# A change to a kernel

A Trainium2 kernel in raw Bass. Each change is traced through the code before it is run; then its result is given, and at the end why.

## The inputs

From the reference program:

~~~python
kernel_name = 'mk_seq_postln_d1_jaxref_r4_cb6094'
_drawn_inputs = setup_inputs
def setup_inputs(seed: int=0):
    np.random.seed(seed)
    _w = jnp.asarray
    def _L0_attn_setup():
        import jax, jax.numpy as jnp
        import numpy as np
        B, T, D = (4, 1024, 256)
        def _rmsnorm(y, w):
            return y * jax.lax.rsqrt(jnp.mean(y * y, axis=-1, keepdims=True) + 1e-06) * w
        key = jax.random.key(seed)
        ks = jax.random.split(key, 6)
        std = np.sqrt(2.0 / D).astype(np.float32)
        return {'x': jax.random.normal(ks[0], (B, T, D), dtype=jnp.float32), 'Wr': jax.random.normal(ks[1], (D, D), dtype=jnp.float32) * std, 'Wk': jax.random.normal(ks[2], (D, D), dtype=jnp.float32) * std, 'Wv': jax.random.normal(ks[3], (D, D), dtype=jnp.float32) * std, 'Wo': jax.random.normal(ks[4], (D, D), dtype=jnp.float32) * std, 'decay': jnp.ones((D,), dtype=jnp.float32) * 0.99, 'ln_w': jnp.ones((D,), dtype=jnp.float32)}
    _L0_attn_in = _L0_attn_setup()
    def _L0_ffn_setup():
        import jax, jax.numpy as jnp
        import numpy as np
        def _binarize(w):
            alpha = jax.lax.stop_gradient(jnp.mean(jnp.abs(w), axis=1, keepdims=True))
            bw = alpha * jnp.sign(w)
            return w + jax.lax.stop_gradient(bw - w)
        key = jax.random.key(seed)
        k1, k2, k3, k4, k5 = jax.random.split(key, 5)
        D, H = (256, 1024)
        x = jax.random.normal(k1, (64, 196, D), dtype=jnp.float32)
        w1 = jax.random.normal(k2, (H, D), dtype=jnp.float32) * 0.02
        b1 = jax.random.normal(k3, (H,), dtype=jnp.float32) * 0.02
        w2 = jax.random.normal(k4, (D, H), dtype=jnp.float32) * 0.02
        b2 = jax.random.normal(k5, (D,), dtype=jnp.float32) * 0.02
        return {'x': x, 'w1': w1, 'b1': b1, 'w2': w2, 'b2': b2}
    _L0_ffn_in = _L0_ffn_setup()
    _d = {'L0_attn_x': _L0_attn_in['x'], 'L0_attn_Wr': _L0_attn_in['Wr'], 'L0_attn_Wk': _L0_attn_in['Wk'], 'L0_attn_Wv': _L0_attn_in['Wv'], 'L0_attn_Wo': _L0_attn_in['Wo'], 'L0_attn_decay': _L0_attn_in['decay'], 'L0_attn_ln_w': _L0_attn_in['ln_w'], 'L0_ffn_w1': _L0_ffn_in['w1'], 'L0_ffn_b1': _L0_ffn_in['b1'], 'L0_ffn_w2': _L0_ffn_in['w2'], 'L0_ffn_b2': _L0_ffn_in['b2']}
    _x0 = _d['L0_attn_x']
    _d['L0_attn_x'] = jax.random.normal(jax.random.fold_in(jax.random.key(seed), 1), (8, 2048, 256), dtype=_x0.dtype)
    del _x0
    return _d
def setup_inputs(seed=0):
    import zlib
    import numpy as np
    out = dict(_drawn_inputs(seed))
    spreads = {'L0_attn_decay': (0.9900000095367432, 0.2), 'L0_attn_ln_w': (1.0, 0.2)}
    factors = {'L0_ffn_b1': 8.0, 'L0_ffn_b2': 2.923}
    for name, (base, spread) in spreads.items():
        noise = np.random.default_rng([zlib.crc32(name.encode()), seed]).standard_normal(out[name].shape)
        drawn = base * np.exp(spread * noise) if base else spread * noise
        out[name] = jnp.asarray(drawn.astype(out[name].dtype))
    for name, factor in factors.items():
        out[name] = (out[name] * factor).astype(out[name].dtype)
    return out
~~~

## The kernel

This version passes the check below. Parts that the changes do not touch are left out, as marked.

~~~python
import concourse.bass as bass
from concourse import mybir
from contextlib import ExitStack
P = 128
def postln_layer_kernel(nc, x, Wr, Wk, Wv, Wo, decay, ln_w, w1, b1, w2, b2, out):
    fp32, fp16, bf16 = mybir.dt.float32, mybir.dt.float16, mybir.dt.bfloat16
    ALU, ACT, AX = mybir.AluOpType, mybir.ActivationFunctionType, mybir.AxisListType
    B, T, D = x.shape
    H = w1.shape[0]
    CH = 512
    CPB = T // CH
    NCH = B * CPB
    TT = CH // P
    DC = D // P
    HC = H // P
# ... lines 16 to 27 left out
    with ctx:
        def sb(name, shape, dt=fp32):
            return ctx.enter_context(nc.sbuf_tensor(name, shape, dt))
        def sem(name):
            return ctx.enter_context(nc.semaphore(name))
# ... lines 33 to 46 left out
        alpha2_row = sb("alpha2_row", [P, TT // 2, D])
# ... lines 48 to 55 left out
        w1_in = sb("w1_in", [P, HC, D])
        w2_in = sb("w2_in", [P, DC, H])
        w1_sgn = sb("w1_sgn", [P, HC, D], fp16)
# ... lines 59 to 74 left out
        x_hi, x_lo = x_t[:, 0], x_t[:, 1]
# ... lines 76 to 89 left out
        ms = sb("ms", [P, TT])
# ... lines 91 to 100 left out
        x1_st = sb("x1_st", [P, 2, TT, D], fp16)
        x1_t = sb("x1_t", [P, 2, TT, DC, P], fp16)
        x1_hi, x1_lo = x1_t[:, 0], x1_t[:, 1]
        hid = sb("hid", [P, HC, CH])
# ... lines 105 to 110 left out
        z_neg = sb("z_neg", [P, TT])
        z_shift = sb("z_shift", [P, TT])
        warm = sb("warm", [P, 1])
        neg_one = sb("neg_one", [P, 1])
# ... lines 115 to 122 stand in the diff
        ps_s = ctx.enter_context(nc.psum_tensor("ps_s", [P, CH], fp32))
        f1_bank = [ps_f[:, 0, :], ps_f[:, 1, :], ps_r[:, 2, :]]
        NF = len(f1_bank)
        proj_bank = [ps_o[:, 0, :], ps_o[:, 1, :], ps_f[:, 0, :]]
# ... lines 127 to 133 stand in the diff
        ps_womax = ps_f[:, 0, 0:2]
        ps_arow = ps_s[:, CH - D:CH]
        w_max_16 = w_max[:, :].bitcast(bf16)[:, 1::2]
        s_proj_in = [sem(f"proj_in_s{n}") for n in range(3)]
        s_wo_in, s_w1_in, s_w2_in = (sem(n) for n in ("wo_in_s", "w1_in_s", "w2_in_s"))
        s_decay_in, s_lnw_in, s_b1_in, s_b2_in = (sem(n) for n in ("decay_in_s", "lnw_in_s", "b1_in_s", "b2_in_s"))
        s_zeroed, s_ident, s_const = sem("zeroed_s"), sem("ident_s"), sem("const_s")
        s_wmax, s_wsum = sem("wmax_s"), sem("wsum_s")
        s_setup_pe, s_setup_ev, s_setup_v, s_setup_a = (sem(n) for n in ("setup_pe", "setup_ev", "setup_v", "setup_a"))
        s_sgn, s_sgn2, s_ready = sem("sgn_s"), sem("sgn2_s"), sem("weights_ready_s")
        s_w1T, s_w2T = sem("w1T_s"), sem("w2T_s")
        s_winv, s_wscl, s_proj_hi, s_alpha = sem("winv_s"), sem("wscl_s"), sem("proj_hi_s"), sem("alpha_s")
        s_clip = sem("clip_s")
        s_lnw, s_wo_hi = sem("lnw_s"), sem("wo_hi_s")
        s_passed = [sem("passed_pool_s"), sem("passed_dve_s")]
        s_x_in = [sem(f"x_in_s{n}") for n in range(CPB)]
        s_xscl, s_xun = sem("xscl_s"), sem("xun_s")
        s_xtmp = sem("xtmp_s")
        s_tx, s_xh, s_xl, s_xt = sem("tx_s"), sem("xh_s"), sem("xl_s"), sem("xt_s")
        s_proj, s_r, s_kg, s_kvg = sem("proj_s"), sem("r_s"), sem("kg_s"), sem("kvg_s")
        s_scan, s_y, s_ysq, s_ysqs = sem("scan_s"), sem("y_s"), sem("ysq_s"), sem("ysqs_s")
        s_yq, s_yq2, s_yscl, s_yinv2, s_yh, s_yl = (sem(n) for n in (
            "yq_s", "yq2_s", "yscl_s", "yinv2_s", "yh_s", "yl_s"))
        s_bounds, s_xbounds = sem("bounds_s"), sem("xbounds_s")
        s_sums, s_root = sem("sums_s"), sem("root_s")
        s_o, s_ms, s_rms, s_u = sem("o_s"), sem("ms_s"), sem("rms_s"), sem("u_s")
        s_ust, s_umv, s_uve, s_urstd = sem("ust_s"), sem("umv_s"), sem("uve_s"), sem("urstd_s")
        s_x1, s_t1, s_x1h, s_x1l, s_x1t = sem("x1_s"), sem("t1_s"), sem("x1h_s"), sem("x1l_s"), sem("x1t_s")
        s_hh_odd = sem("hh_odd_s")
        s_issued = sem("issued_s")
# ... lines 164 to 170 stand in the diff
        s_zneg, s_zshift = sem("zneg_s"), sem("zshift_s")
        s_stored = [sem(f"stored_s{n}") for n in range(CPB)]
        def stand_alone(eng):
            eng.sem_inc(s_passed[eng is nc.vector], 1)
        def steps_of(eng, prologue, step):
            prologue()
            with eng.Fori(0, B - 1) as b:
                for j in range(CPB):
                    step(b * CPB + j, b, j, NCH)
            for j in range(CPB):
                step((B - 1) * CPB + j, B - 1, j, CPB - j)
# ... lines 182 to 185 left out
        def tile_groups(left):
            n = HC // 2 if left > 2 else 1
            return [slice(h, h + n) for h in range(0, HC, n)]
        POOL_TILES = [1, 3]
        ACT_TILES = [h for h in range(HC) if h not in POOL_TILES]
        pairs = [slice(h, h + 2) for h in range(0, HC, 2)]
        block = ctx.enter_context(nc.Block())
        @block.sync
        def _(sp):
# ... lines 195 to 207 left out
            sp.dma_start(w1_in[:, :, :], w1.rearrange("(c p) d -> p c d", p=P)).then_inc(s_w1_in, 16)
            sp.dma_start(w2_in[:, :, :], w2.rearrange("(c p) h -> p c h", p=P)).then_inc(s_w2_in, 16)
# ... lines 210 to 212 left out
            sp.dma_start(b2_row[:, :, :], b2.rearrange("(o n d) -> o n d", o=1, n=1).to_broadcast(
                [P, TT, D])).then_inc(s_b2_in, 16)
            load(3, 0, 3)
            sp.wait_ge(s_sgn, 1)
            sp.dma_start(w1T[:, :, :, :].rearrange("p hc dc t -> p (hc dc) t"),
                         w1_sgn[:, :, :].rearrange("p hc d -> p (hc d)"), transpose=True).then_inc(s_w1T, 16)
# ... lines 219 to 224 left out
            def step(i, b, j, left):
# ... lines 226 to 228 left out
                if left > 2:
# ... lines 230 to 232 left out
                    transpose(x1_t, x1_st).then_inc(s_x1t, 16)
# ... lines 234 to 243 left out
            for n in range(CPB):
                sp.wait_ge(s_stored[n], 16 + 16 * B + (16 if n == CPB - 1 else 0))
        @block.tensor
        def _(pe):
# ... lines 248 to 253 left out
            def TX(c, b, j, first=False, slot=0):
                if not first:
                    pe.wait_ge(s_kg, DC * c)
                    pe.wait_ge(s_kvg, DC * c)
                pe.wait_ge(s_x_in[j], 16 * b + 16)
                transposes(x_bank[slot][:, 0:DC, :], x_in[j], c).then_inc(s_tx, 1)
            def R(c, first, looped=True, ecs=range(DC), slot=0, ms=range(3)):
# ... lines 261 to 264 left out
                for ec in ecs:
                    for m in ms:
                        if m == 0 and (ec or slot):
                            pe.wait_ge(s_kg, DC * c + ec)
                        if m == 1 and (ec or slot):
                            pe.wait_ge(s_kvg, DC * c + ec)
                        if m == 2 and (ec or not first):
                            pe.wait_ge(s_r, DC * c + ec)
                        if m == 2 and not ec and looped:
                            pe.wait_ge(s_gelu, HC * c - 2 * HC + 6)
# ... lines 275 to 290 left out
            def O(c, k, last_chunk=False):
                dst = o_last if last_chunk else o_tok
                if k < 2:
                    pe.wait_ge(s_ysqs, c + 1)
# ... lines 295 to 320 left out
            def T1(c, j, first):
                pe.wait_ge(s_x1, TT * c + TT)
                if not first:
                    pe.wait_ge(s_gelu, HC * c)
                transposes(ps_f[:, :, :], res[j], c).then_inc(s_t1, 1)
            def F1(c, left, tiles=range(HC), moved=False, gates=2, sums_of=None):
# ... lines 327 to 330 left out
                for hc in tiles:
                    if hc == 0 and moved:
                        pe.wait_ge(s_gelu, HC * c)
                    if hc == NF - 1:
                        pe.wait_ge(s_r, DC * c + DC * min(left, gates))
                    if hc >= NF:
                        pe.wait_ge(s_gelu, HC * c + hc - NF + 1)
                    if sums_of is not None:
                        pe.wait_ge(s_ysqs, sums_of + 1)
                        pe.wait_ge(s_yq, sums_of + 1)
                        if left > 3:
                            pe.wait_ge(s_xtmp, sums_of + 3)
# ... lines 343 to 351 left out
            def sum_xbound(c):
                pe.wait_ge(s_xsq, c + 1)
                nc.tensor.matmul(ps_bounds[:, DC:DC + 1], ones_16[:, :], bounds_16[:, DC:DC + 1], start=True,
                                 stop=True).then_inc(s_xbounds, 1)
            def sum_bounds(c, left):
# ... lines 357 to 361 left out
                if left > 3:
                    pe.wait_ge(s_xtmp, c + 2)
                nc.tensor.matmul(ps_bounds[:, 0:n], ones_16[:, :], bounds_16[:, 0:n], start=True,
                                 stop=True).then_inc(s_bounds, 1)
            def sum_wmax(dst, m, n, maxima):
                pe.wait_ge(s_wmax, maxima)
                nc.tensor.matmul(dst, ones_16[:, :], w_max_16[:, m:m + n], start=True,
                                 stop=True).then_inc(s_wsum, 1)
            def F2(c, left, pieces):
# ... lines 371 to 375 left out
                for tiles, hcs in pieces:
                    for hc in hcs:
                        if tiles[0] == 0:
                            pe.wait_ge(s_hl, HC * c + hc + 1)
# ... lines 380 to 386 left out
            def F2_last(c):
                pe.wait_ge(s_zmul, 2 * c)
                for hc in range(HC):
                    pe.wait_ge(s_hl, HC * c + hc + 1)
# ... lines 391 to 416 left out
            def prologue():
# ... lines 418 to 420 left out
                for n in range(3):
                    proj_transposes(n)
                    if n == 0:
                        pe.wait_ge(s_xtmp, 1)
                        sum_wmax(ps_wmax[:, 0:1], 0, 1, 1)
                    if n == 1:
                        pe.wait_ge(s_wscl, 1)
                        sum_wmax(ps_wmax[:, 1:2], 1, 1, 2)
                for n in range(TT):
                    nc.tensor.transpose(ps_f[:, 1, 0:P], ident[:, :], ident[:, :])
                R(0, True, looped=False, ecs=(0,), ms=(0,))
                pe.wait_ge(s_wscl, 2)
                sum_wmax(ps_wmax[:, 2:3], 2, 1, 3)
                R(0, True, looped=False, ecs=(0,), ms=(1,))
                pe.wait_ge(s_wscl, 3)
                sum_xbound(1)
                R(0, True, looped=False, ecs=(0,), ms=(2,))
                wo_transposes()
# ... lines 439 to 469 stand in the diff
                if left > 2:
                    F2(i, left, [((0, 2), range(0, HC))] + odd)
                elif left > 1:
                    F2(i, left, [((0, 2), range(0, 2))])
                    T1(i + 1, (j + 1) % CPB, False)
# ... lines 475 to 477 left out
                if left > 1:
                    F1(i + 1, left - 1, range(0, 2), left > 2)
                if left > 2:
                    pe.wait_ge(s_ms, i + 2)
                    sum_bounds(i + 2, left)
                    F1(i + 1, left - 1, range(2, 3), True)
# ... lines 484 to 488 left out
                    if left > 3:
                        R(i + 3, False)
                elif left > 1:
                    F1(i + 1, left - 1, range(2, HC))
            steps_of(pe, prologue, step)
        @block.scalar
        def _(act):
            def xh(c, j, slot=0):
                act.wait_ge(s_tx, c + 1)
                act.wait_ge(s_xscl, c + 1)
                nc.scalar.activation(flat(x_split[slot][0]), banks(x_bank[slot][:, 0:DC, :]), ACT.Copy,
                                     scale=x_scl[:, j, 0:1]).then_inc(s_xh, 1)
            def r_gates(c, j, ecs=range(DC)):
                act.wait_ge(s_xun, c + 1)
                for ec in ecs:
# ... lines 504 to 515 stand in the diff
                act.wait_ge(s_xscl, c + 1)
                act.wait_ge(s_xt, 16 * c - 32)
                nc.scalar.activation(x_st[:, 0], x_in[j][:, :, :], ACT.Copy,
                                     scale=x_scl[:, j, 0:1]).then_inc(s_xh, 1)
            def x1h_rows(c, j):
                act.wait_ge(s_x1, TT * c + TT)
                act.wait_ge(s_x1t, 16 * c)
                nc.scalar.activation(x1_st[:, 0], res[j][:, :, :], ACT.Copy, scale=X1S).then_inc(s_x1h, 1)
            def x1h(c, nth):
                act.wait_ge(s_t1, nth)
                nc.scalar.activation(flat(x1_hi), banks(ps_f[:, :, :]), ACT.Copy, scale=X1S).then_inc(s_x1h, 1)
            def gelu(c, tiles=range(HC)):
                for hc in tiles:
                    act.wait_ge(s_f1, HC * c + hc + 1)
                    nc.scalar.activation(hid[:, hc, :], f1_bank[hc % NF], ACT.Gelu,
                                         bias=b1c[:, hc:hc + 1],
                                         scale=f1_scale[:, hc:hc + 1]).then_inc(s_gelu, 1)
# ... lines 533 to 539 stand in the diff
                nc.scalar.activation(x_sq[:, :, :], x_in[j][:, :, :], ACT.Square,
                                     accum_out=bounds[:, DC:DC + 1]).then_inc(s_xsq, 1)
            def norm1(c, b, j):
                act.wait_ge(s_ushift, c)
                act.wait_ge(s_stored[j], 16 * b + 16)
                for tt in range(TT):
                    nc.scalar.activation(res[j][:, tt, :], u[:, tt, :], ACT.Identity, bias=u_shift[:, tt:tt + 1],
                                         scale=u_rstd[:, tt:tt + 1]).then_inc(s_x1, 1)
# ... lines 548 to 558 left out
            def hh(c, part):
                act.wait_ge(s_gelu, HC * c + part.stop)
                nc.scalar.activation(hid_hi[:, part, :], hid[:, part, :], ACT.Copy,
                                     scale=hid_scale[:, :]).then_inc(s_hh, part.stop - part.start)
# ... lines 563 to 569 left out
            act.wait_ge(s_setup_v, 1)
# ... lines 571 to 577 left out
            def clip_table(n):
                cols = slice(n * CH, (n + 1) * CH)
                for dc in range(DC):
                    nc.scalar.activation(clip_g[:, dc, cols], steps[:, cols], ACT.Exp, bias=log_clip[:, :],
                                         scale=dec_c[:, 2, dc:dc + 1]).then_inc(s_setup_a, 1)
            def wo_split_hi():
                act.wait_ge(s_setup_pe, 4)
                act.wait_ge(s_lnw, 1)
                for dc in range(DC):
                    nc.scalar.activation(wo_hi[:, dc, :], ps_f[:, 1, dc * D:(dc + 1) * D], ACT.Copy,
                                         scale=lnw_scl[:, dc:dc + 1]).then_inc(s_wo_hi, 1)
            def signs(src, dst, landed, done_s):
                act.wait_ge(landed, 16)
                nc.scalar.activation(dst[:, :, :], src[:, :, :], ACT.Sign).then_inc(done_s, 1)
# ... lines 592 to 608 stand in the diff
                act.wait_ge(s_setup_a, 2)
                act.wait_ge(s_const, 1)
                clip_table(0)
# ... lines 612 to 646 stand in the diff
                norm1(i + 1, b + (j + 1) // CPB, (j + 1) % CPB)
                x1h_rows(i + 1, (j + 1) % CPB)
                r_gates(i + 2, (j + 2) % CPB, (1,))
                if left > 3:
                    xh_rows(i + 3, (j + 3) % CPB)
            def step(i, b, j, left):
                if left == 2:
                    x1h(i + 1, 2)
                if left > 2:
                    ysq(i + 2, (0,))
                    if left > 4:
                        xsq(i + 4, b + 1, j, looped=True)
                    ysq(i + 2, (1,))
# ... lines 660 to 683 left out
        def _(dve):
            def xl(c, j, slot=0):
                dve.wait_ge(s_xh, c + 1)
                nc.vector.scalar_tensor_tensor(out=flat(x_split[slot][1]), in0=banks(x_bank[slot][:, 0:DC, :]),
                                               scalar=x_scl[:, j, 0:1], in1=flat(x_split[slot][0]), op0=ALU.mult,
                                               op1=ALU.subtract).then_inc(s_xl, 1)
            def take_xbound(c, j):
                dve.wait_ge(s_xbounds, c + 1)
                nc.vector.tensor_scalar(x_scl[:, j, 1:2], ps_bounds[:, DC:DC + 1], TINY, 1.0 / TOP ** 2, ALU.max,
                                        ALU.mult).then_inc(s_xtmp, 1)
            def take_bounds(c, xj=None):
                dve.wait_ge(s_bounds, c + 1)
                nc.vector.tensor_reduce(y_q[:, 0:1], ps_bounds[:, 0:DC], AX.X, ALU.add).then_inc(s_yq, 1)
                if xj is not None:
                    nc.vector.tensor_scalar(x_scl[:, xj, 1:2], ps_bounds[:, DC:DC + 1], TINY, 1.0 / TOP ** 2, ALU.max,
                                            ALU.mult).then_inc(s_xtmp, 1)
# ... lines 700 to 702 left out
            def kvs(c, j, ec, between=None):
                dve.wait_ge(s_xun, c + 1)
                dve.wait_ge(s_proj, 6 * c + 3 * ec + 1)
                nc.vector.scalar_tensor_tensor(out=k_sb[:, ec, :], in0=ps_r[:, 0, :], scalar=x_scl[:, j, 2:3],
                                               in1=clip_g[:, ec, j * CH:(j + 1) * CH], op0=ALU.mult,
                                               op1=ALU.mult).then_inc(s_kg, 1)
                if between is not None:
                    between()
                dve.wait_ge(s_proj, 6 * c + 3 * ec + 2)
                dve.wait_ge(s_kg, DC * c + ec + 1)
# ... lines 713 to 719 stand in the diff
                nc.vector.tensor_tensor_scan(state[j % 2][:, ec, :], decay_f[:, ec, :], kvg[:, ec, :], first,
                                             ALU.mult, ALU.add).then_inc(s_scan, 1)
                dve.wait_ge(s_scan, 2 * c + ec + 1)
# ... lines 723 to 729 stand in the diff
                                               op1=ALU.subtract).then_inc(s_yl, 1)
            def mean_sq(c):
                dve.wait_ge(s_sums, c + 1)
                nc.vector.tensor_scalar(ms[:, :], ps_s[:, 0:TT], 1.0 / D, 4.0 * EPS_RMS, ALU.mult,
                                        ALU.add).then_inc(s_ms, 1)
            def residual1(c, j, src=o_tok, first=False):
                dve.wait_ge(s_rms, c + 1)
                if not first:
# ... lines 738 to 744 left out
            def ustats(c):
                for tt in range(TT):
                    dve.wait_ge(s_u, TT * c + tt + 1)
                    nc.vector.bn_stats(u_st[:, tt, :], u[:, tt, :]).then_inc(s_ust, 1)
                dve.wait_ge(s_ust, TT * c + TT)
                stand_alone(dve)
                for tt in range(TT):
                    nc.vector.bn_aggr(u_mv[:, tt, :], u_st[:, tt, :]).then_inc(s_umv, 1)
            def norm1(c, b, j):
                dve.wait_ge(s_urstd, c + 1)
                dve.wait_ge(s_stored[j], 16 * b + 16)
                for tt in range(TT):
                    nc.vector.tensor_scalar(res[j][:, tt, :], u[:, tt, :], u_mv[:, tt, 0:1], u_rstd[:, tt:tt + 1],
                                            ALU.subtract, ALU.mult).then_inc(s_x1, 1)
# ... lines 759 to 762 left out
            def x1l_rows(c, j):
                dve.wait_ge(s_x1h, c + 1)
                nc.vector.scalar_tensor_tensor(out=x1_st[:, 1], in0=res[j][:, :, :], scalar=X1S,
                                               in1=x1_st[:, 0], op0=ALU.mult, op1=ALU.subtract).then_inc(s_x1l, 1)
            def x1l(c):
                dve.wait_ge(s_x1h, c + 1)
# ... lines 769 to 781 stand in the diff
            def zmul(c, halves):
                for half in halves:
                    dve.wait_ge(s_f2, 2 * c + half + 1)
                    nc.vector.tensor_tensor(z_t[:, 2 * half:2 * half + 2, :], o_tok[:, 2 * half:2 * half + 2, :],
                                            alpha2_row[:, :, :], ALU.mult).then_inc(s_zmul, 1)
# ... lines 787 to 790 left out
            def diagonal():
                dve.wait_ge(s_hidden, 1)
# ... lines 793 to 795 left out
            def z_last(c, j):
                dve.wait_ge(s_x1b, 16 * c + 16)
                dve.wait_ge(s_zneg, c)
                for tt in range(TT):
                    dve.wait_ge(s_f2, 2 * c + tt + 1)
                    nc.vector.tensor_tensor(z_t[:, tt, :], z_bank[tt], alpha2_row[:, 0, :], ALU.mult).then_inc(s_zmul, 1)
# ... lines 802 to 818 left out
            chain = sem("dve_setup_chain")
# ... lines 820 to 840 left out
            nc.vector.tensor_scalar_max(dec_c[:, 1, :], dec_c[:, 1, :], CLIP_DEC).then_inc(s_setup_v, 1)
# ... lines 842 to 853 left out
            def wo_maxima():
                dve.wait_ge(s_wo_in, 16)
                dve.wait_ge(s_lnw_in, 16)
                nc.vector.tensor_reduce(w_max[:, 3:4], wo_in[:, :, :], AX.XY, ALU.max,
                                        apply_absolute_value=True).then_inc(s_wmax, 1)
                nc.vector.tensor_reduce(w_max[:, 4:5], lnw_c[:, :], AX.X, ALU.max,
                                        apply_absolute_value=True).then_inc(s_wmax, 1)
            def wo_scale():
                dve.wait_ge(s_wsum, 4)
                link(nc.vector.tensor_scalar_max(w_max[:, 3:5], ps_womax, TINY_ROOT))
                link(nc.vector.tensor_scalar(w_max[:, 3:4], w_max[:, 3:4], w_max[:, 4:5], 1.0 / TOP, ALU.mult,
                                             ALU.mult))
                nc.vector.tensor_copy(wo_inv[:, :], w_max[:, 3:4])
                link(nc.vector.reciprocal(w_scl[:, 3:4], w_max[:, 3:4]))
                nc.vector.tensor_scalar(lnw_scl[:, :], lnw_c[:, :], w_scl[:, 3:4], None, ALU.mult).then_inc(s_lnw, 1)
            def wo_split_lo():
                dve.wait_ge(s_wo_hi, DC)
                for dc in range(DC):
                    last = nc.vector.scalar_tensor_tensor(out=wo_lo[:, dc, :], in0=ps_f[:, 1, dc * D:(dc + 1) * D],
                                                          scalar=lnw_scl[:, dc:dc + 1], in1=wo_hi[:, dc, :],
                                                          op0=ALU.mult, op1=ALU.subtract)
                last.then_inc(s_setup_v, 1)
            def hidden_bound():
                dve.wait_ge(s_alpha, HC)
                dve.wait_ge(s_b1_in, 16)
                link(nc.vector.scalar_tensor_tensor(out=hid_bound[:, 0, :], in0=b1c[:, :], scalar=-1.0,
                                                    in1=b1c[:, :], op0=ALU.mult, op1=ALU.max))
                link(nc.vector.tensor_tensor(hid_bound[:, 1, :], hid_bound[:, 0, :], alpha1[:, :], ALU.add))
                nc.vector.tensor_reduce(w_max[:, 5:6], hid_bound[:, 1, :], AX.X, ALU.max).then_inc(s_wmax, 1)
# ... lines 883 to 958 stand in the diff
                    zmul(i, (0,))
                if left > 2:
                    take_bounds(i + 2, j if left > 4 else None)
# ... lines 962 to 964 left out
                if left > 2:
                    yl(i + 2)
# ... lines 967 to 978 left out
        def _(pool):
            def scales(c, j):
                pool.wait_ge(s_xtmp, c + 1)
                nc.gpsimd.tensor_tensor(x_scl[:, j, 0:1], x_scl[:, j, 1:2], neg_half[:, 0:1], ALU.pow).then_inc(s_xscl, 1)
            def unscales(c, j):
                pool.wait_ge(s_xscl, c + 1)
                nc.gpsimd.tensor_tensor(x_root[:, :], x_scl[:, j, 0:1], x_scl[:, j, 1:2], ALU.mult).then_inc(s_xroot, 1)
                pool.wait_ge(s_xroot, c + 1)
                nc.gpsimd.tensor_tensor(x_scl[:, j, 2:5], w_inv[:, :],
                                        x_root[:, :].to_broadcast([P, 3]), ALU.mult).then_inc(s_xun, 1)
# ... lines 989 to 1000 left out
            def ysqs(c):
                pool.wait_ge(s_ysq, 2 * c + 2)
                nc.gpsimd.tensor_tensor(y_sqs[:, :], y_sq[:, 0, :], y_sq[:, 1, :], ALU.add).then_inc(s_ysqs, 1)
            def root_rms(c):
                pool.wait_ge(s_ms, c + 1)
                nc.gpsimd.tensor_tensor(root[:, :], ms[:, :], neg_half[:, :], ALU.pow).then_inc(s_root, 1)
# ... lines 1007 to 1010 left out
            def root_u(c, shifted=False):
# ... lines 1012 to 1021 left out
            def hh_odd(c, part):
                pool.wait_ge(s_gelu, HC * c + part.stop)
                nc.gpsimd.tensor_scalar(hid_hi[:, part, :], hid[:, part, :], hid_scale[:, :], 1.0, ALU.mult,
                                        ALU.mult).then_inc(s_hh_odd, 1)
# ... lines 1026 to 1066 left out
            pool.wait_ge(s_setup_v, 1)
# ... lines 1068 to 1070 left out
            scales(0, 0)
            pool.wait_ge(s_winv, 1)
            unscales(0, 0)
            def clip_min(n):
                for dc in range(DC):
                    pool.wait_ge(s_setup_a, 3 + DC * n + dc)
                    nc.gpsimd.tensor_scalar(clip_g[:, dc, n * CH:(n + 1) * CH], clip_g[:, dc, n * CH:(n + 1) * CH],
                                            1.0, 1.0, ALU.min, ALU.mult).then_inc(s_clip, 1)
            def prologue():
                clip_min(0)
                scales(1, 1)
                unscales(1, 1)
# ... lines 1083 to 1105 stand in the diff
                if left > 2:
                    ysqs(i + 2)
                    y_scale(i + 2)
                    y_unscale(i + 2)
                if left > 2:
                    root_rms(i + 2)
                if left in (2, 3):
                    for h in POOL_TILES:
                        hh_odd(i + 1, slice(h, h + 1))
                if left > 4:
                    scales(i + 4, j)
                    unscales(i + 4, j)
                if left > 1:
                    root_z(i)
# ... lines 1120 to 1125 stand in the diff
_OUTS = [((8, 2048, 256), 'float32')]
def kernel(**inputs):
    import numpy as _np
    import concourse.bacc as _bacc
# ... lines 1130 to 1144 left out
~~~

## The check

Each version is built for the chip and then run in the instruction-level simulator with its race detector on. The run must end, and the outputs must be finite and agree with the reference within bounds. A version can fail by a data race, a semaphore race, a deadlock, NaN or inf, wrong values, a read of memory that it has not written, or a refusal by the build. The simulator fills memory that was never written with NaN and refuses most reads of bytes that still belong to an earlier tile.

## Change 1, to the kernel above

~~~diff
--- before.py
+++ after.py
@@ -115,8 +115,8 @@
         neg_half = sb("neg_half", [P, TT])
         halves = sb("halves", [P, 2])
         z_t = w1_in[:, 0:TT, :]
-        abs_w1 = hid[:, 0:HC // 2, :].rearrange("p a (b d) -> p (a b) d", d=D)
-        abs_w2 = hid[:, HC // 2:HC, :].rearrange("p (c a) t -> p c (a t)", c=DC)
+        y_second = x1_st[:, :, :, :].rearrange("p s tt d -> p (s tt d)").bitcast(fp32).rearrange(
+            "p (c t) -> p c t", c=DC)
         ps_o = ctx.enter_context(nc.psum_tensor("ps_o", [P, 2, CH], fp32))
         ps_f = ctx.enter_context(nc.psum_tensor("ps_f", [P, 2, CH], fp32))
         ps_r = ctx.enter_context(nc.psum_tensor("ps_r", [P, 3, CH], fp32))
@@ -127,7 +127,7 @@
         o_tok = ps_o[:, :, :].rearrange("p a (b d) -> p (a b) d", d=D)
         z_bank = [t[:, n, 0:D] for t in (ps_o, ps_r) for n in range(2)]
         o_last = ps_r[:, 0:2, :].rearrange("p a (b d) -> p (a b) d", d=D)
-        x_bank, x_split = [ps_r, ps_o], [(x_hi, x_lo), (x1_hi, x1_lo)]
+        x_bank, x_split = [ps_r, ps_o, ps_f], [(x_hi, x_lo), (x1_hi, x1_lo), (x_hi, x_lo)]
         ps_bounds = ps_s[:, TT:TT + DC + 1]
         bounds_16 = bounds[:, :].bitcast(bf16)[:, 1::2]
         ps_wmax = ps_s[:, TT + DC + 1:TT + DC + 7]
@@ -164,7 +164,7 @@
         s_f1, s_gelu, s_hh, s_hl = sem("f1_s"), sem("gelu_s"), sem("hh_s"), sem("hl_s")
         s_f2, s_zmul, s_x1b, s_zadd = sem("f2_s"), sem("zmul_s"), sem("x1b_s"), sem("zadd_s")
         s_diag, s_arow = sem("diag_s"), sem("arow_s")
-        s_hidden = sem("hidden_s")
+        s_hidden, s_row = sem("hidden_s"), sem("alpha2_row_s")
         s_xsq, s_xroot = sem("xsq_s"), sem("xroot_s")
         s_zst, s_zmv, s_zve, s_zrstd, s_zout = sem("zst_s"), sem("zmv_s"), sem("zve_s"), sem("zrstd_s"), sem("zout_s")
         s_uneg, s_ushift = sem("uneg_s"), sem("ushift_s")
@@ -439,31 +439,25 @@
                 sum_wmax(ps_womax, 3, 2, 5)
                 TX(1, 0, 1, True, slot=1)
                 R(0, True, looped=False, ecs=(1,))
-                R(1, False, looped=False, ecs=(0,), slot=1)
-                pe.wait_ge(s_xtmp, 2)
-                sum_bounds(0, 0)
+                R(1, False, looped=False, ecs=(0,), slot=1, ms=range(2))
+                sum_bounds(0, NCH)
+                R(1, False, looped=False, ecs=(0,), slot=1, ms=(2,))
+                pe.wait_ge(s_setup_v, 2)
+                TX(2, 0, 2, True, slot=2)
                 R(1, False, looped=False, ecs=(1,), slot=1)
                 O(0, 0)
+                R(2, False, looped=False, ecs=(0,), slot=2, ms=range(2))
                 pe.wait_ge(s_ms, 1)
-                sum_xbound(2)
-                TX(2, 0, 2)
-                pe.wait_ge(s_xtmp, 3)
-                sum_bounds(1, 0)
-                R(2, False, looped=False, ecs=(0,), ms=range(2))
+                sum_bounds(1, NCH)
+                R(2, False, looped=False, ecs=(0,), slot=2, ms=(2,))
+                R(2, False, looped=False, ecs=(1,), slot=2)
                 T1(0, 0, True)
+                sum_wmax(ps_wmax[:, 5:6], 5, 1, 6)
                 O(1, 1)
-                pe.wait_ge(s_ms, 2)
-                sum_wmax(ps_wmax[:, 5:6], 5, 1, 6)
                 pe.wait_ge(s_w1T, 16)
-                F1(0, NCH, range(NF))
-                pe.wait_ge(s_ready, 2)
-                sum_xbound(3)
-                F1(0, NCH, range(NF, HC))
+                F1(0, NCH, gates=3)
                 pe.wait_ge(s_xtmp, 4)
                 alpha2_to_row()
-                pe.wait_ge(s_gelu, 6)
-                R(2, False, looped=False, ecs=(0,), ms=(2,))
-                R(2, False, looped=False, ecs=(1,))
                 pe.wait_ge(s_w2T, 16)
             def step(i, b, j, left):
                 odd = [((1,), range(0, HC)), ((3,), range(0, HC))]
@@ -504,12 +498,12 @@
                     act.wait_ge(s_proj, 6 * c + 3 * ec + 3)
                     nc.scalar.activation(r_tanh[:, ec, :], ps_r[:, 2, :], ACT.Tanh,
                                          scale=x_scl[:, j, 4:5]).then_inc(s_r, 1)
-            def ysq(c, ecs=range(DC)):
+            def ysq(c, ecs=range(DC), y=y):
                 for ec in ecs:
                     act.wait_ge(s_y, 2 * c + ec + 1)
                     nc.scalar.activation(y_sq[:, ec, :], y[:, ec, :], ACT.Square,
                                          accum_out=bounds[:, ec:ec + 1]).then_inc(s_ysq, 1)
-            def yh(c):
+            def yh(c, y=y):
                 act.wait_ge(s_yscl, c + 1)
                 nc.scalar.activation(y_hi[:, :, :], y[:, :, :], ACT.Copy, scale=y_scl[:, :]).then_inc(s_yh, 1)
             def xh_rows(c, j):
@@ -533,7 +527,7 @@
             def xsq(c, b, j, first=False, looped=False):
                 act.wait_ge(s_x_in[j], 16 * b + 16)
                 if looped:
-                    act.wait_ge(s_xbounds, CPB)
+                    act.wait_ge(s_xbounds, 2)
                     act.wait_ge(s_bounds, c - 2)
                 elif not first:
                     act.wait_ge(s_xbounds, c)
@@ -592,17 +586,17 @@
             def alphas1():
                 act.wait_ge(s_w1_in, 16)
                 for hc in range(HC):
-                    nc.scalar.activation(abs_w1[:, hc, :], w1_in[:, hc, :], ACT.Abs,
+                    nc.scalar.activation(w1_in[:, hc, :], w1_in[:, hc, :], ACT.Abs,
                                          accum_out=alpha1[:, hc:hc + 1]).then_inc(s_alpha, 1)
             def alphas2():
                 act.wait_ge(s_w2_in, 16)
                 for dc in range(DC):
-                    nc.scalar.activation(abs_w2[:, dc, :], w2_in[:, dc, :], ACT.Abs,
+                    nc.scalar.activation(w2_in[:, dc, :], w2_in[:, dc, :], ACT.Abs,
                                          accum_out=alpha2[:, dc:dc + 1]).then_inc(s_alpha, 1)
             def take_alpha2_row():
                 act.wait_ge(s_arow, 1)
                 for n in range(TT // 2):
-                    nc.scalar.activation(alpha2_row[:, n, :], ps_arow, ACT.Copy)
+                    nc.scalar.activation(alpha2_row[:, n, :], ps_arow, ACT.Copy).then_inc(s_row, 1)
             def prologue():
                 proj_split_hi(0)
                 proj_split_hi(1)
@@ -612,35 +606,42 @@
                 proj_split_hi(2)
                 xsq(1, 0, 1)
                 r_gates(0, 0, (0,))
+                xh(1, 1, slot=1)
                 wo_split_hi()
-                xh(1, 1, slot=1)
-                signs(w1_in, w1_sgn, s_w1_in, s_sgn)
+                clip_table(1)
                 r_gates(0, 0, (1,))
-                clip_table(1)
-                ysq(0)
+                ysq(0, (0,))
+                xsq(2, 0, 2)
+                ysq(0, (1,))
                 r_gates(1, 1, (0,))
                 yh(0)
+                xh(2, 2, slot=2)
+                signs(w1_in, w1_sgn, s_w1_in, s_sgn)
+                clip_table(2)
+                r_gates(1, 1, (1,))
                 signs(w2_in, w2_sgn, s_w2_in, s_sgn2)
-                r_gates(1, 1, (1,))
-                xsq(2, 0, 2)
+                act.wait_ge(s_ysqs, 1)
+                ysq(1, y=y_second)
+                xsq(3, 0, 3, looped=True)
                 alphas1()
-                act.wait_ge(s_ysqs, 1)
-                ysq(1)
-                xh(2, 2)
-                yh(1)
-                clip_table(2)
+                r_gates(2, 2, (0,))
+                yh(1, y_second)
+                alphas2()
                 x1h(0, 1)
-                alphas2()
-                xsq(3, 0, 3)
+                clip_table(3)
+                r_gates(2, 2, (1,))
                 nc.scalar.activation(warm[:, :], ones_col[:, :], ACT.Gelu)
                 act.wait_ge(s_ready, 1)
-                gelu(0, range(0, HC - 2))
+                gelu(0, range(0, 2))
                 act.wait_ge(s_ready, 2)
-                hh(0, tile_groups(NCH)[0])
-                gelu(0, range(HC - 2, HC))
+                hh(0, pairs[0])
+                gelu(0, range(2, 4))
+                gelu(0, range(4, 6))
+                hh(0, pairs[2])
+                gelu(0, range(6, 8))
+                x1h_rows(1, 1)
+                xh_rows(3, 3)
                 take_alpha2_row()
-                clip_table(3)
-                second_part(0, 0, 0, NCH)
             def second_part(i, b, j, left):
                 hh(i, tile_groups(left)[1])
                 r_gates(i + 2, (j + 2) % CPB, (0,))
@@ -713,7 +714,7 @@
                 nc.vector.scalar_tensor_tensor(out=kvg[:, ec, :], in0=ps_r[:, 1, :], scalar=x_scl[:, j, 3:4],
                                                in1=k_sb[:, ec, :], op0=ALU.mult,
                                                op1=ALU.mult).then_inc(s_kvg, 1)
-            def scans(c, j, ec):
+            def scans(c, j, ec, y=y):
                 dve.wait_ge(s_kvg, DC * c + ec + 1)
                 dve.wait_ge(s_r, DC * c + ec + 1)
                 first = state[(j + 1) % 2][:, ec, CH - 1:CH] if j % CPB else 0.0
@@ -723,7 +724,7 @@
                 nc.vector.scalar_tensor_tensor(out=y[:, ec, :], in0=r_tanh[:, ec, :], scalar=1.0,
                                                in1=state[j % 2][:, ec, :], op0=ALU.add,
                                                op1=ALU.mult).then_inc(s_y, 1)
-            def yl(c):
+            def yl(c, y=y):
                 dve.wait_ge(s_yh, c + 1)
                 nc.vector.scalar_tensor_tensor(out=y_lo[:, :, :], in0=y[:, :, :], scalar=y_scl[:, :],
                                                in1=y_hi[:, :, :], op0=ALU.mult,
@@ -769,13 +770,17 @@
                 nc.vector.scalar_tensor_tensor(out=flat(x1_lo), in0=banks(ps_f[:, :, :]), scalar=X1S,
                                                in1=flat(x1_hi), op0=ALU.mult,
                                                op1=ALU.subtract).then_inc(s_x1l, 1)
-            def hl(c, part, tail=None):
-                if tail is None:
-                    dve.wait_ge(s_hh, HC * c + (HC // 2 if part.stop <= HC // 2 else HC))
+            def hl(c, part, tail=None, first=False):
+                if first and pairs.index(part) % 2:
+                    dve.wait_ge(s_hh_odd, pairs.index(part) // 2 + 1)
+                elif first:
+                    dve.wait_ge(s_hh, part.start // 2 + 2)
+                elif tail is None:
+                    dve.wait_ge(s_hh, HC * c - HC // 2 + (HC // 2 if part.stop <= HC // 2 else HC))
                 elif part.start in POOL_TILES:
-                    dve.wait_ge(s_hh_odd, len(POOL_TILES) * tail + POOL_TILES.index(part.start) + 1)
+                    dve.wait_ge(s_hh_odd, 2 + len(POOL_TILES) * tail + POOL_TILES.index(part.start) + 1)
                 else:
-                    dve.wait_ge(s_hh, HC * (NCH - 2) + len(ACT_TILES) * tail + ACT_TILES.index(part.start) + 1)
+                    dve.wait_ge(s_hh, HC * (NCH - 2) - HC // 2 + len(ACT_TILES) * tail + ACT_TILES.index(part.start) + 1)
                 nc.vector.scalar_tensor_tensor(out=hid_lo[:, part, :], in0=hid[:, part, :], scalar=hid_scale[:, :],
                                                in1=hid_hi[:, part, :], op0=ALU.mult,
                                                op1=ALU.subtract).then_inc(s_hl, part.stop - part.start)
@@ -883,76 +888,80 @@
                 nc.vector.tensor_scalar_mul(f1_scale[:, :], alpha1[:, :], 1.0 / (D * X1S)).then_inc(s_ready, 1)
             def hidden_scale():
                 dve.wait_ge(s_wsum, 5)
-                dve.wait_ge(s_alpha, HC + DC)
                 link(nc.vector.tensor_scalar_max(w_max[:, 5:6], ps_wmax[:, 5:6], TINY))
                 link(nc.vector.reciprocal(w_scl[:, 5:6], w_max[:, 5:6]))
                 nc.vector.tensor_scalar_mul(hid_scale[:, :], w_scl[:, 5:6], HTOP).then_inc(s_ready, 1)
+                dve.wait_ge(s_alpha, HC + DC)
                 nc.vector.tensor_scalar(alpha2[:, :], alpha2[:, :], w_max[:, 5:6], 1.0 / (H * HTOP), ALU.mult,
                                         ALU.mult).then_inc(s_hidden, 1)
             def prologue():
+                wo_maxima()
                 take_xbound(1, 1)
                 dve.wait_ge(s_clip, 1)
                 kvs(0, 0, 0)
-                wo_maxima()
                 scans(0, 0, 0)
+                wo_scale()
                 dve.wait_ge(s_clip, 2)
                 kvs(0, 0, 1)
-                wo_scale()
                 xl(1, 1, slot=1)
+                wo_split_lo()
                 scans(0, 0, 1)
-                wo_split_lo()
+                take_bounds(0, 2)
                 dve.wait_ge(s_clip, 2 * DC)
                 kvs(1, 1, 0)
-                take_bounds(0)
+                scans(1, 1, 0, y_second)
                 yl(0)
-                scans(1, 1, 0)
+                xl(2, 2, slot=2)
                 kvs(1, 1, 1)
                 mean_sq(0)
-                scans(1, 1, 1)
-                take_xbound(2, 2)
+                scans(1, 1, 1, y_second)
                 residual1(0, 0, first=True)
                 ustats(0)
-                take_bounds(1)
-                xl(2, 2)
+                dve.wait_ge(s_clip, 3 * DC)
+                kvs(2, 2, 0)
+                take_bounds(1, 3)
                 norm1(0, 0, 0)
-                yl(1)
+                yl(1, y_second)
+                hidden_bound()
                 x1l(0)
                 mean_sq(1)
-                dve.wait_ge(s_clip, 3 * DC)
-                kvs(2, 2, 0)
-                hidden_bound()
+                scans(2, 2, 0)
+                hidden_scale()
                 residual1(1, 1)
-                hidden_scale()
+                ustats(1)
                 diagonal()
-                ustats(1)
-                take_xbound(3, 3)
-                hl(0, pairs[0])
+                hl(0, pairs[0], first=True)
+                norm1(1, 0, 1)
+                hl(0, pairs[1], first=True)
+                hl(0, pairs[2], first=True)
+                x1l_rows(1, 1)
+                hl(0, pairs[3], first=True)
+                kvs(2, 2, 1)
+                scans(2, 2, 1)
+                dve.wait_ge(s_row, TT // 2)
             def first_part(i, b, j, left):
                 parts = tile_groups(left)
                 residual1(i + 1, (j + 1) % CPB, o_tok if left > 2 else o_last)
                 if left > 2:
                     ustats(i + 1)
                     kvs(i + 2, (j + 2) % CPB, 0, between=lambda: hl(i, pairs[0]))
-                else:
-                    for part in parts[:2]:
-                        hl(i, part, 0)
-                    ustats(i + 1)
-                    norm1(i + 1, b + (j + 1) // CPB, (j + 1) % CPB)
-            def step(i, b, j, left):
-                parts = tile_groups(left)
-                if left > 2:
                     for part in pairs[1:]:
                         hl(i, part)
                     x1l_rows(i + 1, (j + 1) % CPB)
                     scans(i + 2, (j + 2) % CPB, 0)
                     kvs(i + 2, (j + 2) % CPB, 1)
                     scans(i + 2, (j + 2) % CPB, 1)
-                elif left > 1:
+                else:
+                    for part in parts[:2]:
+                        hl(i, part, 0)
+                    ustats(i + 1)
+                    norm1(i + 1, b + (j + 1) // CPB, (j + 1) % CPB)
                     for part in parts[2:5]:
                         hl(i, part, 0)
                     x1l(i + 1)
                     for part in parts[5:]:
                         hl(i, part, 0)
+            def step(i, b, j, left):
                 if left > 3:
                     xl_rows(i + 3, (j + 3) % CPB)
                 if left > 1:
@@ -1083,23 +1092,26 @@
                 clip_min(1)
                 y_scale(0)
                 y_unscale(0)
+                scales(2, 2)
                 ysqs(0)
+                unscales(2, 2)
                 root_rms(0)
-                scales(2, 2)
-                unscales(2, 2)
+                clip_min(2)
                 root_u(0)
                 y_scale(1)
                 y_unscale(1)
                 ysqs(1)
-                clip_min(2)
+                scales(3, 3)
                 root_rms(1)
-                scales(3, 3)
                 unscales(3, 3)
                 clip_min(3)
+                pool.wait_ge(s_ready, 2)
+                root_u(1, True)
+                hh_odd(0, pairs[1])
+                hh_odd(0, pairs[3])
                 pool.wait_ge(s_b2_in, 16)
             def step(i, b, j, left):
                 if left > 1:
-                    root_u(i + 1, left > 2)
                     x1b(i, j)
                 if left == 2:
                     x1b(i + 1, (j + 1) % CPB)
@@ -1120,6 +1132,8 @@
                 else:
                     for half in range(2):
                         root_z_half(i, half)
+                if left > 2:
+                    root_u(i + 2, left > 3)
             steps_of(pool, prologue, step)
 _INS = ['L0_attn_x', 'L0_attn_Wr', 'L0_attn_Wk', 'L0_attn_Wv', 'L0_attn_Wo', 'L0_attn_decay', 'L0_attn_ln_w',
         'L0_ffn_w1', 'L0_ffn_b1', 'L0_ffn_w2', 'L0_ffn_b2']
~~~

### Trace

1. Hunks in order.
- `abs_w1`/`abs_w2` views of `hid` go; `y_second`, an fp32 view of `x1_st`, comes.
- `x_bank`/`x_split` gain slot 2 (`ps_f`, `x_hi`/`x_lo`).
- New semaphore `s_row`.
- PE prologue: `TX(2)` in slot 2, whole of `R(2)` before `T1(0)`, `sum_bounds(…, NCH)` replaces `sum_xbound(2)` and `(3)`, `F1(0, gates=3)`.
- ACT: `y=` parameters, `s_xbounds` threshold 2, in-place Abs on `w1_in`/`w2_in`, `s_row` increments, new prologue without `second_part(0)`.
- DVE: `y=` parameters, new `hl` thresholds, `s_alpha` wait moved, new prologue, the head of `step` moved to the tail of `first_part`.
- Pool: new prologue, `root_u(1, True)`, two `hh_odd`, `root_u(i + 2, left > 3)` at the step end.

2. `y_second` shape. `x1_st` is 2·4·256 = 2048 fp16 per partition, so 1024 fp32 = `DC`·`CH` = 2·512. The sizes match, and `.bitcast` on a view is already used for `bounds_16`.

3. Is `y_second` overwritten early? Writer: `scans(1,1,ec,y_second)`. Readers: `ysq(1)`, `yh(1)` on ACT and `yl(1)` on DVE. The next writer is `x1h_rows(1,1)` on ACT, which waits `s_x1 >= 8`. Increments 5 to 8 come from DVE `norm1(1,0,1)`, issued after `yl(1, y_second)` on a FIFO queue. `x1l_rows(1,1)` writes the other half later on DVE behind `s_x1h`. Closed. Its wait `s_x1t >= 16` was also met at this call before; the source is left out.

4. Does `scans(2,2,0)` overwrite `y` too soon? Readers of chunk 0 are `ysq(0)`, `yh(0)`, `yl(0)`. `yl(0)` waits `s_yh >= 1`, and DVE issues it before `kvs(2,2,0)`, whose `s_kvg` 5 `scans(2,2,0)` waits for. `r_tanh[0]` rewritten by `r_gates(2,2,(0,))`: ACT has passed `ysq(1)`, waiting `s_y >= 4`, so both chunk-1 reads are over.

5. Slot 2 on `ps_f`. Prior readers: `proj_split_hi(2)` and `proj_split_lo(2)` (`proj_bank[2]`), `wo_scale` (`ps_womax`), `wo_split_hi`, `wo_split_lo`. PE waits `s_setup_v >= 2`, given by the last `wo_split_lo`, which waits `s_wo_hi` and follows `wo_scale`. `xh(2)` overwrites `x_hi` after `s_tx >= 3`; PE completes in order, so `R(0)` is done. The next write of `ps_f` is `T1(0,0,True)`, which waits `s_x1 >= 4`. `norm1(0)` is issued after `xl(2,2,slot=2)`, which itself waited `s_xh >= 3`. Both reads of the bank are finished.

6. `R(2)` banks. m=0 waits `s_kg >= 4`, m=1 waits `s_kvg >= 4`, m=2 waits `s_r >= 4`; for ec=1 all are 5. Then `F1(0)` hc=2 uses `ps_r[:,2]` and waits `s_r >= 0 + 2*3 = 6`, the last tanh of chunk 2. `ps_r[:,0:2]` stays live until `kvs(2,2,1)`; `R(3)` follows `sum_bounds(2)`, whose new input `ysq(2)` needs `s_y` 6, after `kvs(2,2,1)`. The gate inside `sum_bounds` is left out, but this is the order of the steady loop.

7. Bank `ps_s`: does any PE write meet a read? `sum_bounds(0)`: `s_xtmp >= 2`, after `take_xbound(1)`. `O(0,0)` follows `R(1)` ec 1, which waits `s_kg >= 3` from `kvs(1,1,0)`, issued after `take_bounds(0,2)`. `sum_bounds(1)`: `s_ms >= 1` and `s_xtmp >= 3`. `sum_wmax(…,6)`: `s_wmax >= 6` comes from `hidden_bound`, issued after `take_bounds(1,3)`. `O(1,1)` then writes sums while `hidden_scale` still has to read column 5. Could that collide? On DVE `mean_sq(1)` waits `s_sums >= 2` and precedes `hidden_scale`, so the read starts after those writes. `alpha2_to_row` follows `diagonal`, which waits `s_hidden`; its own gate is left out. `ps_arow` is read by ACT before `ysq(2)` in queue order. Clean as printed.

8. Bound counters. `s_xbounds` now ends at 2: `xsq(2)` waits 2, `xsq(3, looped=True)` waits 2 and `s_bounds >= 1`, loop `xsq(4)` waits 2 and `s_bounds >= 2`. `s_xtmp`: 1, `take_xbound(1)` 2, `take_bounds(0,2)` 3, `take_bounds(1,3)` 4. Step 0's `sum_bounds(2)` waits 4. `scales(2,2)` waits 3, `scales(3,3)` waits 4. These agree.

9. `hl` thresholds. ACT gives `s_hh` 2 for `pairs[0]`, 4 for `pairs[2]`; first formula: 0//2+2 = 2, 4//2+2 = 4. Pool gives `s_hh_odd` 1 and 2; formula 1//2+1 = 1, 3//2+1 = 2. Loop c=1: 8-4+4 = 8 after four more, 12 after eight. Middle c=10: 80 after half, with 4+9·8 = 76 before. Tail 0, c = 30: base 8·30-4 = 236 = 4+29·8. Pool base 2. All match. `hh_odd` waits `s_ready >= 2` first, so `hid_scale` exists.

10. Does `gelu(1)` overwrite `hid` before Pool's read? It waits `s_f1`; `F1(1)` follows `F2(0)`, which waits `s_hl` per tile, and `hl` on odd pairs waits `s_hh_odd`. Closed for the first two tile groups, and later tiles follow in queue order.

11. In-place Abs. `signs(w1_in)` precedes `alphas1` and `signs(w2_in)` precedes `alphas2` on ACT, and waits in between reach back to them (`ysq(1)` on `s_y` 4, behind `s_r` 4; `r_gates(2,2,(0,))` on `s_proj` 15, behind `s_ysq` 4), so signs see the originals. Each Abs reads and writes the same range elementwise. `z_t` over `w1_in` is written by DVE after `hidden_bound` waited `s_alpha >= 8`. `alpha2` is scaled after `s_alpha >= 10`.

12. DVE/Pool rotation. The old `step` head becomes the tail of `first_part`, with the same order across the boundary; the calling line is left out. Old `root_u(i+1, left>2)` at step start equals new `root_u(i+2, left>3)` at the previous end; left=3 gives the last chunk unshifted, left=2 none. ACT `norm1(2)` waits `s_ushift >= 2`: `root_u(1, True)` and `root_u(2, True)`. Increments of `s_x1` pass from DVE to ACT only after ACT waited for 8.

13. Deadlock walk. DVE `wo_maxima` needs DMAs; PE womax sum 4; `TX(1)`; ACT `xh(1)` before `wo_split_hi`; DVE `wo_scale` gives `s_lnw`. `kvs(0,0,1)` needs `s_proj` 4, from `R(0)` ec 1 after `s_kg` 1. `sum_bounds(0)` needs `ysq(0)` and `xsq(2)`; ACT reaches both with `s_y` 2. `kvs(1,1,0)` needs `s_clip` 4 from `clip_min(1)`, which needs `clip_table(1)`, already issued. `xl(2)`: `s_xscl` 3, from `scales(2,2)`. `kvs(2,2,0)`: `s_clip` 6, `clip_min(2)` before `root_u(0)` needs `clip_table(2)`, issued before `r_gates(1,1,(1,))`. `take_bounds(1,3)` needs `ysq(1)`, `xsq(3)`. `yl(1)` needs `yh(1)` after `r_gates(2,2,(0,))`, `s_proj` 15, issued by PE after `sum_bounds(1)`. `x1l(0)` needs `T1(0)` after `R(2)`, `s_kg` 5. `mean_sq(1)` needs `O(1,1)`, `s_wmax` 6 and `s_ysqs` 2. `norm1(1)` needs `clip_min(3)` and `s_ready` 2; ACT `clip_table(3)` precedes gelu. `s_row` 2 follows `xh_rows(3,3)` and `s_arow`, with diagonal already done. No cycle.

14. Buffers `y_hi`, `y_sqs`. `yh(1)` needs `s_yscl` 2, which needs `sum_bounds(1)`, issued after `O(0,0)` on PE. `ysqs(1)` follows `root_rms(0)`, which waited `s_ms` 1. Nothing open.

15. Weighing. No printed line yields a fault. The riskiest new access is `x1h_rows(1,1)` over `y_second`, closed by `act.wait_ge(s_x1, TT * c + TT)`; next is column 5 of `ps_wmax` beside `O(1,1)`, closed by `mean_sq(1)` ahead of `hidden_scale`. Remaining risk lies in waits on omitted lines. The forecast is a pass.

Verdict before the run: it passes the check (chance of passing: 82 in 100).

### Result

The version passed the check. It also gave the right result on a Trainium2 chip.

## Why change 1 passed

A near version failed with a data race:

~~~text
RaceCondition: Single-core race (core 0)
READ(alpha2_row) without proper synchronization with prior op WRITE(alpha2_row) which is Activation instruction #63, but this READ is only synchronized with Activation instructions through #62.
Prior Instruction I-2319 : ACT Activation wait:S[arow_s]>=1 out=[dt.float32@alpha2_row_set:[[512, 128], [1, 256]]] in=[dt.float32@ps_s_set+256:[[512, 128], [1, 256]], 0, 1, 0] func=ActivationFunctionType.Copy 
[cut]
~~~

From that version to this one:

~~~diff
--- before.py
+++ after.py
@@ -165,5 +165,5 @@
         s_f2, s_zmul, s_x1b, s_zadd = sem("f2_s"), sem("zmul_s"), sem("x1b_s"), sem("zadd_s")
         s_diag, s_arow = sem("diag_s"), sem("arow_s")
-        s_hidden = sem("hidden_s")
+        s_hidden, s_row = sem("hidden_s"), sem("alpha2_row_s")
         s_xsq, s_xroot = sem("xsq_s"), sem("xroot_s")
         s_zst, s_zmv, s_zve, s_zrstd, s_zout = sem("zst_s"), sem("zmv_s"), sem("zve_s"), sem("zrstd_s"), sem("zout_s")
@@ -597,5 +597,5 @@
                 act.wait_ge(s_arow, 1)
                 for n in range(TT // 2):
-                    nc.scalar.activation(alpha2_row[:, n, :], ps_arow, ACT.Copy)
+                    nc.scalar.activation(alpha2_row[:, n, :], ps_arow, ACT.Copy).then_inc(s_row, 1)
             def prologue():
                 proj_split_hi(0)
@@ -939,4 +939,5 @@
                 kvs(2, 2, 1)
                 scans(2, 2, 1)
+                dve.wait_ge(s_row, TT // 2)
             def first_part(i, b, j, left):
                 parts = tile_groups(left)
~~~

The change leaves one value easy to lose: `alpha2_row`. ACT writes it in `take_alpha2_row`, and DVE reads it in `zmul`.

Before the change those copies had no increment of their own. `second_part(0, 0, 0, NCH)` came after them on ACT. Its `hh` raised `s_hh` to 8, and DVE's `hl` on the second half waited for `HC * c + HC`, that is 8, before `zmul(0, (0,))`.

Now `take_alpha2_row()` ends the ACT prologue. Every `hl(0, …, first=True)` is met by an earlier `hh` or by Pool, so none of them covers the copies.

The new cover is `.then_inc(s_row, 1)` on each of the `TT // 2` = 2 copies, with `dve.wait_ge(s_row, TT // 2)` ending the DVE prologue.

Without these lines the near version raced. The message names the write to `alpha2_row` as Activation #63, with the read ordered only through #62. The printed output has no offset, so I-2319 is likely the `n = 0` copy. #62 is likely `xh_rows(3, 3)`, waited for through `s_xh`. The reader is likely `zmul(0, (0,))`; the cut text does not name it.

The message fits the rule that a cross-engine read is ordered by a wait that reaches an increment on the write itself or on a later compute instruction of the writing engine; a wait that reaches only earlier instructions, here through #62, does not order it. The Trainium skill's page "Trainium Architecture — The Big Picture" says that engines run independently and synchronize only through semaphores.

The trace in hindsight. The outcome was right, but the deciding access was not tested. Step 13 met `s_row` only as a possible deadlock ("`s_row` 2 follows `xh_rows(3,3)` and `s_arow`"). No step asked who reads `alpha2_row` or noticed that removing `second_part(0)` took away its cover. Step 15 ranked `y_second` and column 5 of `ps_wmax` as riskiest instead.

The counts recheck: `s_r` 6, `s_xtmp` 4, `s_hh` 80 at c = 10 and 236 as the tail base, `s_clip` 4 and 6.

Steps 3, 6, 7, 12 and 13 leaned partly on left-out lines. The pass settles those doubts for the simulator, and the separate chip run gave right values.

To carry over. When a block is moved out of a prologue, list the unsignalled writes that its later increments covered, here the `alpha2_row` copies behind `hh`. Check that each cross-engine reader of such a compute write is still behind a wait on an increment of the write itself, or of a later compute instruction or drain on the writing engine.
